# Separate path for the last edge block (v copy, repeat, second product), with reordered TensorE steps and VectorE tail

A Trainium2 kernel in raw Bass, reviewed for correctness before it was run.

## The reference

~~~python
import numpy as np
import jax
import jax.numpy as jnp
def _softmax(x, axis=-1):
    return jax.nn.softmax(x, axis=axis)
def _gelu(x):
    return jax.nn.gelu(x, approximate=True)
def _silu(x):
    return jax.nn.silu(x)
def _sigmoid(x):
    return jax.nn.sigmoid(x)
def _layernorm(x, axis=-1, eps=1e-05):
    m = jnp.mean(x, axis=axis, keepdims=True)
    v = jnp.var(x, axis=axis, keepdims=True)
    return (x - m) / jnp.sqrt(v + eps)
def _scatter_add(tgt, idx, src, axis=0):
    return tgt.at[idx].add(src)
def _segment_sum(src, seg, n):
    return jax.ops.segment_sum(src, seg, n)
kernel_name = 'mk_gnn_resnorm_d1_gnn_r32_1c1727'
def setup_inputs(seed: int=0):
    np.random.seed(seed)
    _w = jnp.asarray
    def _rec_inputs():
        import jax
        import jax.numpy as jnp
        _gk = jax.random.key(seed)
        x = -0.001812 + 1 * jax.random.normal(jax.random.fold_in(_gk, 1), (3125, 32), jnp.float32)
        _s = jax.random.randint(jax.random.fold_in(_gk, 2), (25000,), 0, 3125, jnp.int32)
        _d = jax.random.randint(jax.random.fold_in(_gk, 3), (25000,), 0, 3125, jnp.int32)
        _loop = jnp.arange(3125, dtype=jnp.int32)
        src = jnp.concatenate([_s, _d, _loop])
        dst = jnp.concatenate([_d, _s, _loop])
        _o = jnp.argsort(dst, stable=True)
        src = src[_o]
        dst = dst[_o]
        edge_attr_10 = jax.random.uniform(jax.random.fold_in(_gk, 12), (53125, 10), jnp.float32, 0.0, 0.999998)
        edge_attr_3 = 0.00158508 + 0.999651 * jax.random.normal(jax.random.fold_in(_gk, 13), (53125, 3), jnp.float32)
        edge_weight = jax.random.uniform(jax.random.fold_in(_gk, 14), (53125,), jnp.float32, 0.0, 0.999997)
        return (x, src, dst, edge_attr_10, edge_attr_3, edge_weight)
    x, src, dst, edge_attr_10, edge_attr_3, edge_weight = _rec_inputs()
    def _L0_gnn_setup():
        import jax, jax.numpy as jnp
        import numpy as np
        SQRT3 = 3.0 ** 0.5
        def _mlp(emb, w1, w2):
            h = jax.nn.relu(emb @ w1 / jnp.sqrt(jnp.float32(w1.shape[0])))
            return h @ w2 / jnp.sqrt(jnp.float32(w2.shape[0]))
        key = jax.random.key(seed)
        ks = jax.random.split(key, 10)
        N, E = (10000, 5000)
        x = jax.random.normal(ks[0], (N, 32), jnp.float32)
        edge_src = jax.random.randint(ks[1], (E,), 0, N)
        edge_dst = jax.random.randint(ks[2], (E,), 0, N)
        edge_vec = jax.random.normal(ks[3], (E, 3), jnp.float32)
        emb = jax.random.uniform(ks[4], (E, 10), jnp.float32)
        norm = jax.random.uniform(ks[5], (E,), jnp.float32)
        fc1_w1 = jax.random.normal(ks[6], (10, 16), jnp.float32)
        fc1_w2 = jax.random.normal(ks[7], (16, 512), jnp.float32)
        fc2_w1 = jax.random.normal(ks[8], (10, 16), jnp.float32)
        fc2_w2 = jax.random.normal(ks[9], (16, 384), jnp.float32)
        return dict(x=x, edge_src=edge_src, edge_dst=edge_dst, edge_vec=edge_vec, emb=emb, norm=norm, num_nodes=N, fc1_w1=fc1_w1, fc1_w2=fc1_w2, fc2_w1=fc2_w1, fc2_w2=fc2_w2)
    _L0_gnn_all = _L0_gnn_setup()
    _L0_gnn_in = {k: v for k, v in _L0_gnn_all.items() if k in ('fc1_w1', 'fc1_w2', 'fc2_w1', 'fc2_w2')}
    del _L0_gnn_all
    return {'x': x, 'src': src, 'dst': dst, 'edge_attr_10': edge_attr_10, 'edge_attr_3': edge_attr_3, 'edge_weight': edge_weight, 'L0_gnn_fc1_w1': _L0_gnn_in['fc1_w1'], 'L0_gnn_fc1_w2': _L0_gnn_in['fc1_w2'], 'L0_gnn_fc2_w1': _L0_gnn_in['fc2_w1'], 'L0_gnn_fc2_w2': _L0_gnn_in['fc2_w2']}
def reference(x, src, dst, edge_attr_10, edge_attr_3, edge_weight, L0_gnn_fc1_w1, L0_gnn_fc1_w2, L0_gnn_fc2_w1, L0_gnn_fc2_w2):
    import jax
    import jax.numpy as jnp
    def _L0_gnn_ref(x, edge_src, edge_dst, edge_vec, emb, norm, num_nodes, fc1_w1, fc1_w2, fc2_w1, fc2_w2):
        import jax, jax.numpy as jnp
        import numpy as np
        SQRT3 = 3.0 ** 0.5
        def _mlp(emb, w1, w2):
            h = jax.nn.relu(emb @ w1 / jnp.sqrt(jnp.float32(w1.shape[0])))
            return h @ w2 / jnp.sqrt(jnp.float32(w2.shape[0]))
        E = edge_vec.shape[0]
        r = edge_vec / jnp.linalg.norm(edge_vec, axis=1, keepdims=True)
        sh1 = SQRT3 * r
        xs, xd = (x[edge_src], x[edge_dst])
        s1 = jnp.concatenate([xs[:, :8], xd[:, :8]], axis=1)
        v1 = jnp.concatenate([xs[:, 8:].reshape(E, 8, 3), xd[:, 8:].reshape(E, 8, 3)], axis=1)
        w = _mlp(emb, fc1_w1, fc1_w2)
        Wss = w[:, 0:128].reshape(E, 16, 8)
        Wvv = w[:, 128:256].reshape(E, 16, 8)
        Wsv = w[:, 256:384].reshape(E, 16, 8)
        Wvs = w[:, 384:512].reshape(E, 16, 8)
        a1 = 1.0 / jnp.sqrt(32.0)
        vdot1 = jnp.einsum('euk,ek->eu', v1, sh1) / SQRT3
        s_t = a1 * (jnp.einsum('eu,euw->ew', s1, Wss) + jnp.einsum('eu,euw->ew', vdot1, Wvv))
        v_t = a1 * (jnp.einsum('eu,euw->ew', s1, Wsv)[:, :, None] * sh1[:, None, :] + jnp.einsum('euk,euw->ewk', v1, Wvs))
        w2 = _mlp(emb, fc2_w1, fc2_w2)
        Ass = w2[:, 0:64].reshape(E, 8, 8)
        Avv = w2[:, 64:128].reshape(E, 8, 8)
        Bss = w2[:, 128:192].reshape(E, 8, 8)
        Bvv = w2[:, 192:256].reshape(E, 8, 8)
        Csv = w2[:, 256:320].reshape(E, 8, 8)
        Cvs = w2[:, 320:384].reshape(E, 8, 8)
        a2 = 1.0 / jnp.sqrt(16.0)
        vdot2 = jnp.einsum('euk,ek->eu', v_t, sh1) / SQRT3
        scal = a2 * (jnp.einsum('eu,euw->ew', s_t, Ass) + jnp.einsum('eu,euw->ew', vdot2, Avv))
        gates = a2 * (jnp.einsum('eu,euw->ew', s_t, Bss) + jnp.einsum('eu,euw->ew', vdot2, Bvv))
        vecs = a2 * (jnp.einsum('eu,euw->ew', s_t, Csv)[:, :, None] * sh1[:, None, :] + jnp.einsum('euk,euw->ewk', v_t, Cvs))
        edge_out = jnp.concatenate([jnp.tanh(scal), (vecs * jnp.tanh(gates)[:, :, None]).reshape(E, 24)], axis=1)
        edge_out = edge_out * norm[:, None]
        return jax.ops.segment_sum(edge_out, edge_dst, num_segments=num_nodes)
    x = _layernorm(x + _L0_gnn_ref(x, src, dst, edge_attr_3, edge_attr_10, edge_weight, 3125, L0_gnn_fc1_w1, L0_gnn_fc1_w2, L0_gnn_fc2_w1, L0_gnn_fc2_w2), axis=-1)
    return x
_drawn_inputs = setup_inputs
def setup_inputs(seed=0):
    import zlib
    import numpy as np
    out = dict(_drawn_inputs(seed))
    spreads = {}
    factors = {}
    for name, (base, spread) in spreads.items():
        noise = np.random.default_rng([zlib.crc32(name.encode()), seed]).standard_normal(out[name].shape)
        drawn = base * np.exp(spread * noise) if base else spread * noise
        out[name] = jnp.asarray(drawn.astype(out[name].dtype))
    for name, factor in factors.items():
        out[name] = (out[name] * factor).astype(out[name].dtype)
    return out
~~~

## The kernel before

This version passed the check below.

Parts that the change does not touch are left out, as marked.

~~~python
import math
from contextlib import ExitStack
import concourse.bass as bass
from concourse import mybir
F32 = mybir.dt.float32
BF16 = mybir.dt.bfloat16
I32 = mybir.dt.int32
ALU = mybir.AluOpType
ACT = mybir.ActivationFunctionType
AX = mybir.AxisListType
N = 3125
E = 53125
D = 32
TE = 128
T = 4
BE = TE * T
NB = -(-E // BE)
EP = NB * BE
TILES = NB * T
WIN = 42
PARTS = 3
OH = 10
P = 125
NT = N // P
OC = 40
HID = 10
SB = 12
SUPERS = -(-NB // SB)
CHUNK = 32 * NT
CA = 16
CB = 4
KP = 5
TA = CA * T
HALVES = ((0, 13), (13, NT))
FIRST = 8
STRIPES = ((0, 112), (112, P))
SQRT3 = math.sqrt(3.0)
EPS = 1e-5
def program(nc, xp, xt, src_t, dst_t, dst_rows, base_col, bases_row, emb, vec_t, wgt, w1, w2a, w2b, out):
    ctx = ExitStack()
    with ctx:
        def sb(name, shape, dt=F32):
            return ctx.enter_context(nc.sbuf_tensor(name, shape, dt))
        def sem(name):
            return ctx.enter_context(nc.semaphore(name))
# ... lines 46 to 53 left out
        rank_c = sb("rank_c", [KP, WIN, PARTS])
        rank_high = sb("rank_high", [KP, WIN, PARTS], BF16)
        spread_s = sb("spread_s", [KP, WIN, PARTS])
        spread = sb("spread", [KP, WIN, PARTS], BF16)
        strip_sum = sb("strip_sum", [128, D])
        sel_w = sb("sel_w", [128, 8])
        sel_g = sb("sel_g", [128, 4, 8])
        of_group = sb("of_group", [128, 4])
        of_part = sb("of_part", [128, 4])
        sum_m = sb("sum_m", [128, 4, 8])
        rep_m = sb("rep_m", [128, 4, 16, 8], BF16)
        less = [sb(f"less{n}", [128, 128], BF16) for n in range(2)]
        w_first = sb("w_first", [96, 2, 128], BF16)
        w_f = sb("w_f", [128, 128])
        w_z = sb("w_z", [128, 2, D])
        no_rows = sb("no_rows", [WIN, PARTS, D], BF16)
        place_r = [sb(f"place{n}", [KP, CB * BE], BF16) for n in range(3)]
        src_i = sb("src_i", [128, TILES], I32)
        dst_i = sb("dst_i", [128, TILES], I32)
# ... lines 73 to 78 left out
        ext = sb("ext", [128, 1])
        misfits = sb("misfits", [1, 1], I32)
        e_dram = nc.dram_tensor("e_dram", (PARTS, NB * HID, BE), BF16, kind="Internal").ap()
        x_dram = nc.dram_tensor("x_dram", (N + WIN, PARTS, D), BF16, kind="Internal").ap()
        place_dram = nc.dram_tensor("place_dram", (KP, NB * BE), BF16, kind="Internal").ap()
# ... lines 84 to 91 left out
        fe_r = [sb(f"fe{n}", [128, T, 4, 32]) for n in range(2)]
        along_r = [sb(f"along{n}", [128, T, 3, 16]) for n in range(2)]
        f_r = [sb(f"f{n}", [128, BE]) for n in range(2)]
        h1_r = [sb(f"h1_{n}", [128, BE]) for n in range(2)]
        h2_r = [sb(f"h2_{n}", [128, BE]) for n in range(3)]
        p_s = sb("p_s", [128, 4, BE])
        z_s = sb("z_s", [128, 4, BE])
        u_r = [sb(f"u{n}", [128, BE]) for n in range(2)]
        v_s = sb("v_s", [128, BE], BF16)
        m1 = sb("m1", [128, T, 4, 16])
        m2 = sb("m2", [128, T, 2, 16])
        gsc = sb("gsc", [128, T, 16])
        m4 = sb("m4", [128, T, 3, 8])
        m5_r = [sb(f"m5_{n}", [128, T, 3, 8]) for n in range(2)]
        acc = sb("acc", [128, 4 * CHUNK])
        eo_all = sb("eo_all", [128, NB, T, OC])
        late = eo_all[:].rearrange("p b t c -> p (b t c)")
        at = [20 * T * OC]
        def early(rows, size):
# ... lines 111 to 131 left out
        dst_w = sb("dst_w", [128, T])
        eo_s = z_s[:, 0, 0:T * D].rearrange("p (t d) -> p t d", t=T)
        oh_w = z_s[:, 1:3, :].rearrange("p a e -> p (a e)")[:, 0:T * P].rearrange("p (t m) -> p t m", t=T)
        centre = sb("centre", [128, D])
        xt_n = sb("xt_n", [128, CHUNK])
# ... lines 137 to 139 left out
        ps = ctx.enter_context(nc.psum_tensor("ps", [128, 8, 512], F32))
        f_ps = ps[:, 4, :]
        s2_ps = ps[:, 5, :]
        h1_ps = ps[:, 5, :]
        rows_ps = ps[:, 4, 0:T * D].rearrange("p (t d) -> p t d", t=T)
        h2_ps = ps[:, 6, :]
        v_ps = ps[:, 7, :]
        node_bank = {NB - 3: 4, NB - 2: 5}
        oht_ps = ps[0:WIN * PARTS, 6, :]
        ohs_ps = ps[:, 4, T * D:T * D + T * WIN].rearrange("p (t m) -> p t m", t=T)
        turned_ps = ps[:, 7, :]
        last_ps = ps[:, 0, :]
        src_loaded = sem("src_loaded")
        xt_loaded = sem("xt_loaded")
# ... lines 154 to 162 left out
        weights_loaded = sem("weights_loaded")
        wgt_loaded = sem("wgt_loaded")
        nodes_loaded = sem("nodes_loaded")
        pool_consts = sem("pool_consts")
        zeroed = sem("zeroed")
        acc_zeroed = sem("acc_zeroed")
        setup_step = sem("setup_step")
        consts_ready = sem("consts_ready")
        rep_step = sem("rep_step")
        misfit_parts = sem("misfit_parts")
        misfit_sum = sem("misfit_sum")
        misfits_ready = sem("misfits_ready")
        warm_set = sem("warm_set")
        n2_ready = sem("n2_ready")
        r4_step = sem("r4_step")
        norm_ready = sem("norm_ready")
        x_part_ready = sem("x_part_ready")
        x_rest_ready = sem("x_rest_ready")
        x_stored = sem("x_stored")
# ... lines 182 to 209 left out
        p_done = sem("p_done")
        s1_step = sem("s1_step")
        v_step = sem("v_step")
        rep_done = sem("rep_done")
        z_done = sem("z_done")
# ... lines 215 to 243 left out
        STEPS = range(-5, NB + 1)
        @block.sync
        def _(sp):
# ... lines 247 to 305 left out
            load_places(1)
            sp.dma_start(w_z[:].rearrange("p n c -> p (n c)"), w2b).then_inc(weights_loaded, 16)
            sp.dma_start(wgt_s[:], wgt).then_inc(wgt_loaded, 16)
            sp.dma_start(dst_i[:], dst_t).then_inc(dst_loaded, 16)
# ... lines 310 to 436 left out
        def _(act):
# ... lines 438 to 445 left out
            def copy_f(m):
                act.wait_ge(f_turned, m + 1)
                if m >= 2:
                    act.wait_ge(g_done, m - 1)
                nc.scalar.copy(f_r[m % 2][:], f_ps).then_inc(f_copied, 1)
            def copy_u(k):
                act.wait_ge(s2_done, k + 1)
                if k >= 2:
                    act.wait_ge(tr_done, k - 1)
                nc.scalar.copy(u_r[k % 2][:], s2_ps).then_inc(u_ready, 1)
            def copy_sources(m):
                act.wait_ge(gathered[m % 4], 16 * T * (m // 4 + 1))
# ... lines 458 to 474 left out
            def part_of_v(m, n):
                act.wait_ge(s1_step, 3 * m + n + 1)
                nc.scalar.copy(v_s[:], v_ps).then_inc(v_step, 1)
            def hidden_1(m):
                act.wait_ge(h1_done, m + 1)
# ... lines 480 to 482 left out
            def hidden_2(m):
                act.wait_ge(h2_done, m + 1)
                if m >= 3:
                    act.wait_ge(z_done, m - 2)
                nc.scalar.activation(h2_r[m % 3][:], h2_ps, ACT.Relu, scale=1.0 / math.sqrt(10.0)).then_inc(h2_ready, 1)
            def part_of_emb(q, n):
                rows = min(SB, NB - SB * q) * HID
# ... lines 490 to 493 left out
                else:
                    act.wait_ge(e_rest_ready, q + 1)
                nc.scalar.copy(e_part[0:rows, n, :], (e_in if n == 0 else e_rest)[0:rows]).then_inc(e_part_ready, 1)
            def later_emb(i):
                if i >= 3 and i % SB == 3 and i // SB + 1 < SUPERS:
                    part_of_emb(i // SB + 1, 0)
                if i >= 4 and i % SB == 4 and i // SB + 1 < SUPERS:
                    part_of_emb(i // SB + 1, 1)
            def part_of_x(n):
                if n == 0:
                    act.wait_ge(xt_loaded, 32)
                else:
                    act.wait_ge(x_rest_ready, n)
                nc.scalar.copy(x_part[:, :, n, :], xt_s if n == 0 else x_rest).then_inc(x_part_ready, 1)
            act.dma_start(dst_row_i, dst_rows).then_inc(dst_rows_loaded, 16)
            act.dma_start(base_i[:], base_col).then_inc(dst_rows_loaded, 16)
# ... lines 510 to 513 left out
            act.wait_ge(place_ready, 1)
            nc.scalar.copy(place_part[:, 0, :], place_f).then_inc(place_step, 1)
            act.wait_ge(place_ready, 2)
            nc.scalar.copy(place_part[:, 1, :], place_sq).then_inc(place_step, 1)
            part_of_x(1)
            part_of_emb(0, 0)
# ... lines 520 to 524 left out
            act.dma_start(e_dram[:, 0:SB * HID, :].rearrange("n r e -> r n e"), e_part[0:SB * HID]).then_inc(e_stored, 16)
            copy_oht(0)
            act.wait_ge(emb_zeroed, 1)
            act.wait_ge(e_stored, 16)
            for first in (0, 32, 64):
                act.dma_start(emb_r[0][first:first + PARTS * HID], e_dram[:, 0:HID, :]).then_inc(emb_loaded[0], 16)
            for i in STEPS:
                if real(i):
                    hidden_2(i)
                if real(i):
                    part_of_v(i, 0)
                if real(i + 1):
                    hidden_1(i + 1)
                if real(i):
                    part_of_v(i, 1)
                if i == -1:
                    act.wait_ge(n2_ready, 2)
                    nc.scalar.activation(nrm_t[:, TA:TILES], n2_t[:, TA:TILES], ACT.Sqrt).then_inc(norm_ready, 1)
                if real(i + 3) and i < 2:
                    copy_sources(i + 3)
                if real(i + 3):
                    copy_rows(i + 3)
                if real(i + 3) and i >= 2:
                    copy_sources(i + 3)
                if real(i + 4):
                    copy_one_hot(i + 4)
                if real(i + 4) and i + 4 >= 1:
                    copy_oht(i + 4)
                if real(i):
                    part_of_v(i, 2)
                if real(i - 3):
                    tanhs(i - 3)
                if real(i - 1):
                    copy_u(i - 1)
                if real(i + 2):
                    copy_f(i + 2)
                later_emb(i)
            tanhs(NB - 2)
# ... lines 563 to 575 left out
        def _(dve):
# ... lines 577 to 581 left out
            def rest_of_x(n):
                dve.wait_ge(x_part_ready, n + 1)
                nc.vector.tensor_tensor(x_rest, xt_s if n == 0 else x_rest, x_part[:, :, n, :], ALU.subtract).then_inc(x_rest_ready, 1)
            def directions(step, first, end):
                part = slice(first, end)
                if step == 0:
                    dve.wait_ge(vect_loaded if first == 0 else vect_rest_loaded, 16)
                    return nc.vector.tensor_tensor(r4[:, part, 1:4], vt[:, part], vt[:, part], ALU.mult)
                if step == 1:
                    return nc.vector.tensor_reduce(n2_t[:, part], r4[:, part, 1:4], AX.X, ALU.add)
                if step == 2:
                    dve.wait_ge(norm_ready, 1 if first == 0 else 2)
                    return nc.vector.reciprocal(inv_t[:, part], nrm_t[:, part])
                if step == 3:
# ... lines 596 to 607 left out
            for n in range(3):
                last = nc.vector.memset(emb_r[n][:], 0.0)
            last.then_inc(emb_zeroed, 1)
            dve.wait_ge(pool_consts, 5)
            link(nc.vector.tensor_copy(rank[:], rank_i[:]))
# ... lines 613 to 621 left out
            rest_of_x(0)
            link(nc.vector.tensor_scalar(bad, place_f, float(WIN), None, ALU.is_ge))
            dve.wait_ge(place_step, 3)
            nc.vector.tensor_tensor(place_part[:, 2, :], place_sq, place_part[:, 1, :], ALU.subtract).then_inc(place_step, 1)
# ... lines 626 to 631 left out
            dve.wait_ge(misfit_sum, 1)
            nc.vector.tensor_copy(misfits[:], ps[0:1, 7, 0:1]).then_inc(misfits_ready, 1)
            link(nc.vector.tensor_tensor(rank_c[:], rank_c[:], rank_high[:], ALU.subtract))
            link(nc.vector.tensor_scalar(spread_s[:], rank[:], ident[0:KP, 0:1], 2.0, ALU.mult, ALU.mult))
            for row in (1, 2):
                link(nc.vector.tensor_scalar(spread_s[:], spread_s[:], ident[0:KP, row:row + 1], None, ALU.subtract))
            link(nc.vector.scalar_tensor_tensor(out=spread_s[:], in0=rank_high[:], scalar=ident[0:KP, 3:4], in1=spread_s[:],
                                                op0=ALU.mult, op1=ALU.add))
# ... lines 640 to 651 left out
            nc.vector.tensor_tensor(w_first[64:96], w1_s[64:96], w1_mid[64:96], ALU.subtract).then_inc(weights_ready, 1)
            link(nc.vector.tensor_scalar(w_f[:], w2a_s[:, 1, :], c1 * SQRT3, None, ALU.mult))
            nc.vector.scalar_tensor_tensor(out=w_f[:], in0=w2a_s[:, 0, :], scalar=c1, in1=w_f[:], op0=ALU.mult,
                                           op1=ALU.add).then_inc(weights_ready, 1)
            link(nc.vector.tensor_reduce(sel_w[:], ident[:].rearrange("p (j c) -> p c j", j=16), AX.X, ALU.add))
            link(nc.vector.memset(sum_m[:, 3:4, :], 0.0))
            nc.vector.tensor_copy(sum_m[:, 0:3, :], sel_w[:].unsqueeze(1).to_broadcast([128, 3, 8])).then_inc(consts_ready, 1)
            link(nc.vector.tensor_reduce(of_group[:], ident[:].rearrange("p (g c) -> p g c", g=4), AX.X, ALU.add))
            link(nc.vector.tensor_reduce(of_part[:], ident[:].rearrange("p (g n c) -> p n g c", g=4, n=4), AX.XY, ALU.add))
            nc.vector.tensor_scalar(less[1][:], ident[:], of_part[:, 2:3], -1.0, ALU.mult, ALU.mult).then_inc(rep_step, 1)
            link(nc.vector.tensor_tensor(of_part[:, 0:1], of_part[:, 0:1], of_part[:, 1:2], ALU.add))
            link(nc.vector.tensor_tensor(of_part[:, 1:2], of_part[:, 1:2], of_part[:, 2:3], ALU.add))
            link(nc.vector.tensor_tensor(of_part[:, 0:1], of_part[:, 0:1], of_part[:, 2:3], ALU.add))
            nc.vector.tensor_scalar(less[0][:], ident[:], of_part[:, 1:2], -1.0, ALU.mult, ALU.mult).then_inc(rep_step, 1)
            for g in range(4):
                link(nc.vector.tensor_scalar(sel_g[:, g, :], sel_w[:], of_group[:, g:g + 1], of_part[:, 0:1], ALU.mult, ALU.mult))
                nc.vector.tensor_copy(rep_m[:, g], sel_g[:, g, :].unsqueeze(1).to_broadcast([128, 16, 8])).then_inc(rep_step, 1)
            def late_constants():
                dve.wait_ge(weights_loaded, 48)
                link(nc.vector.tensor_scalar(w_z[:], w_z[:], c2, None, ALU.mult))
                nc.vector.tensor_scalar(w_z[:, 0, 16:24], w_z[:, 0, 16:24], SQRT3, None, ALU.mult).then_inc(weights_ready, 1)
                nc.vector.tensor_copy(iota[:], iota_i[:]).then_inc(consts_ready, 1)
                dve.wait_ge(dst_loaded, 16)
                nc.vector.tensor_copy(dst_f[:], dst_i[:]).then_inc(place_ready, 1)
                nc.vector.memset(acc[:], 0.0).then_inc(acc_zeroed, 1)
                link(nc.vector.tensor_reduce(strip_sum[:], ident[:].rearrange("p (g c) -> p c g", g=4), AX.X, ALU.add))
                nc.vector.tensor_scalar(centre[:], strip_sum[:], -1.0 / D, None, ALU.add).then_inc(consts_ready, 1)
            def products(m):
                dve.wait_ge(g_done, m + 1)
                dve.wait_ge(h1_ready, m + 1)
                nc.vector.tensor_tensor(p_s[:], ps[:, 0:4, :], h1_r[m % 2][:].unsqueeze(1).to_broadcast([128, 4, BE]),
                                        ALU.mult).then_inc(p_done, 1)
            def base_of(k):
                if k == 0:
                    dve.wait_ge(bases_loaded, 16)
                return dve.value_load(bases[0:1, k:k + 1], min_val=0, max_val=N - 1)
            def accumulate(k, base):
                dve.wait_ge(node_done, k + 1)
# ... lines 690 to 693 left out
                nodes = acc[:, bass.ds(base, WIN)]
                nc.vector.tensor_tensor(nodes, nodes, ps[:, node_bank.get(k, 6), 0:WIN], ALU.add).then_inc(acc_done, 1)
            def gated(k):
                gates = eo_all[:, k, :, 0:16]
                dve.wait_ge(tanh_done, k + 1)
                if k == 0:
                    dve.wait_ge(wgt_loaded, 16)
                nc.vector.tensor_tensor(gates, gates, wgt_s[:, T * k:T * k + T].unsqueeze(2).to_broadcast([128, T, 16]),
                                        ALU.mult).then_inc(weighed, 1)
            def outputs(k):
                dve.wait_ge(weighed, k + 1)
                nc.vector.tensor_tensor(eo_all[:, k, :, 16:OC].rearrange("p t (u k) -> p t k u", k=3), m5_r[k % 2][:],
                                        eo_all[:, k, :, 0:8].unsqueeze(2).to_broadcast([128, T, 3, 8]),
                                        ALU.mult).then_inc(eo_done, 1)
            def sum_along(m):
                dve.wait_ge(directed, m + 1)
                nc.vector.tensor_reduce(fe_r[m % 2][:, :, 0, 16:32], along_r[m % 2][:].rearrange("p t k u -> p t u k"), AX.X, ALU.add
                                        ).then_inc(along_done, 1)
            def products2(k):
                dve.wait_ge(rep_done, k + 1)
                dve.wait_ge(h2_ready, k + 1)
                nc.vector.tensor_tensor(z_s[:], ps[:, 0:4, :], h2_r[k % 3][:].unsqueeze(1).to_broadcast([128, 4, BE]),
                                        ALU.mult).then_inc(z_done, 1)
            def gates(k):
                dve.wait_ge(tr_done, k + 1)
                if k == 0:
                    dve.wait_ge(r4_ready, 1)
                if k == CA:
                    dve.wait_ge(r4_ready, 2)
                e_ps = (last_ps if k == NB - 1 else turned_ps).rearrange("p (t g c) -> p t g c", t=T, g=4)
                r = r4[:, T * k:T * k + T, 1:4].unsqueeze(3).to_broadcast([128, T, 3, 8])
                nc.vector.tensor_tensor(m4[:], e_ps[:, :, 0:1, 16:24].to_broadcast([128, T, 3, 8]), r,
                                        ALU.mult).then_inc(vec_step, 1)
                r = r4[:, T * k:T * k + T, :].unsqueeze(3).to_broadcast([128, T, 4, 16])
                nc.vector.tensor_tensor(m1[:], e_ps[:, :, :, 0:16], r, ALU.mult).then_inc(fin_step, 1)
                dve.wait_ge(vec_step, k + 1)
# ... lines 730 to 735 left out
            for i in STEPS[:-1]:
                if real(i):
                    products(i)
                if real(i - 3):
                    gates(i - 3)
                if real(i - 1):
                    products2(i - 1)
                if real(i - 5):
                    base = base_of(i - 5)
                if real(i - 4):
                    gated(i - 4)
                if real(i - 5):
                    accumulate(i - 5, base)
                if real(i - 3):
                    gate_sums(i - 3)
                if real(i - 4):
                    outputs(i - 4)
                if real(i + 2):
                    sum_along(i + 2)
                if i == 0:
                    late_constants()
                for step, at_step in enumerate((-2, -2, 0, 0, 0, 1, 1, 1)):
                    if i == at_step:
                        if step >= 1 and step != 2:
                            dve.wait_ge(r4_step, step if step < 2 else step - 1)
                        ins = directions(step, TA, TILES)
                        if step == 1:
                            ins.then_inc(n2_ready, 1)
                        elif step == 7:
                            ins.then_inc(r4_ready, 1)
                        else:
                            ins.then_inc(r4_step, 1)
            o, a, b, c, d = range(NB - 5, NB)
            flag = dve.value_load(misfits[0:1, 0:1], min_val=0, max_val=EP)
            bases_of = {k: base_of(k) for k in (o, a, b)}
            gated(a)
            outputs(a)
            gates(b)
            products2(d)
            gate_sums(b)
            gates(c)
            gated(b)
            gate_sums(c)
            outputs(b)
            accumulate(o, bases_of[o])
            bases_of.update((k, base_of(k)) for k in (c, d))
            gates(d)
            dve.wait_ge(tanh_done, NB - 1)
            gate_sums(d)
            accumulate(a, bases_of[a])
            gated(c)
            outputs(c)
            accumulate(b, bases_of[b])
            gated(d)
            outputs(d)
            accumulate(c, bases_of[c])
            accumulate(d, bases_of[d])
            with dve.If(flag):
                dve.wait_ge(acc_done, NB)
                dve.wait_ge(place_ready, 3)
                nc.vector.memset(acc[:], 0.0).then_inc(fb_step, 1)
                dve.wait_ge(fb_step, 1)
                with dve.Fori(0, NB) as i:
# ... lines 799 to 803 left out
                    with dve.Fori(0, NT) as m:
                        nc.vector.tensor_tensor(oh_w, iota[:].unsqueeze(1).to_broadcast([128, T, P]),
                                                dst_w[:].unsqueeze(2).to_broadcast([128, T, P]), ALU.is_equal).then_inc(fb_oh, 1)
                        dve.wait_ge(fb_oh, i * NT + m + 1)
                        nc.vector.tensor_scalar(dst_w[:], dst_w[:], -float(P), None, ALU.add).then_inc(fb_step, 1)
                        dve.wait_ge(fb_mm, i * NT + m + 1)
                        nodes = acc[0:D, bass.ds(m * P, P)]
                        nc.vector.tensor_tensor(nodes, nodes, ps[0:D, 0, 0:P], ALU.add).then_inc(fb_step, 1)
                        dve.wait_ge(fb_step, i * (2 + 2 * NT) + m * 2 + 5)
                nc.vector.engine_nop().then_inc(sums_ready, 1)
# ... lines 814 to 846 left out
        def _(pe):
            def spread_places(m):
# ... lines 849 to 858 left out
                nc.tensor.matmul(oht_ps, spread[:].rearrange("p m n -> p (m n)"), place_r[(m // CB) % 3][:, first:first + BE],
                                 start=True, stop=True).then_inc(oht_spread, 1)
            def spread_edges(m):
                pe.wait_ge(place_loaded[(m // CB) % 3], 16 * (m // (3 * CB) + 1))
# ... lines 863 to 871 left out
                for t in range(T):
                    last = nc.tensor.matmul(ohs_ps[:, t, :], place_r[(m // CB) % 3][:, first + TE * t:first + TE * t + TE],
                                            spread[:, :, 0], start=True, stop=True)
                last.then_inc(ohs_spread, 1)
            def turn_features(m):
                pe.wait_ge(along_done, m + 1)
                pe.wait_ge(rows_copied, min(m + 2, NB))
                pe.wait_ge(ohs_ready, min(m + 3, NB))
                for t in range(T):
                    last = nc.tensor.transpose(f_ps[:, TE * t:TE * t + TE],
                                               fe_r[m % 2][:, t].rearrange("p g c -> p (g c)"), ident[:])
                last.then_inc(f_turned, 1)
            def sum_1(m):
                pe.wait_ge(p_done, m + 1)
                if m == 0:
                    pe.wait_ge(consts_ready, 1)
                    pe.wait_ge(rep_step, 6)
                if m >= 3:
                    pe.wait_ge(e_free, m - 2)
                for g in range(4):
                    last = nc.tensor.matmul(v_ps[32 * g:32 * g + 32], sum_m[:].rearrange("p n c -> p (n c)"), p_s[:, g, :],
                                            start=True, stop=True)
                last.then_inc(s1_step, 1)
            def less_part(m, n):
                pe.wait_ge(v_step, 3 * m + n + 1)
                nc.tensor.matmul(v_ps, less[n][:], v_s[:], start=False, stop=True, skip_group_check=True).then_inc(s1_step, 1)
            def sum_2(k):
                pe.wait_ge(z_done, k + 1)
                if k == 0:
                    pe.wait_ge(weights_ready, 4)
                    pe.wait_ge(consts_ready, 3)
                pe.wait_ge(h1_ready, min(k + 3, NB))
                if k + 2 >= NB:
                    pe.wait_ge(u_ready, k)
                for g in range(4):
                    last = nc.tensor.matmul(s2_ps[32 * g:32 * g + 32], w_z[:, min(g, 1), :], z_s[:, g, :],
                                            start=True, stop=True)
                last.then_inc(s2_done, 1)
            def over_nodes(k):
                pe.wait_ge(eo_done, k + 1)
                if k == NB - 3:
                    pe.wait_ge(f_copied, NB)
                elif k == NB - 2:
                    pe.wait_ge(u_ready, NB)
                elif k == NB - 1:
                    pe.wait_ge(acc_done, NB - 3)
                elif k + 6 > NB:
                    pe.wait_ge(acc_done, k)
                pe.wait_ge(h2_ready, min(k + 6, NB))
                bank = node_bank.get(k, 6)
                for t in range(T):
                    last = nc.tensor.matmul(ps[32 * t:32 * t + 32, bank, 0:WIN], eo_all[:, k, t, 8:OC], ohs_r[k % OH][:, t, :],
                                            start=True, stop=True)
                last.then_inc(node_done, 1)
            def repeat(k):
                pe.wait_ge(p_done, min(k + 2, NB))
                pe.wait_ge(v_step, 3 * k + 3)
                for g in range(4):
                    last = nc.tensor.matmul(ps[:, g, :], rep_m[32 * g:32 * g + 32, g].rearrange("p j c -> p (j c)"), v_s[32 * g:32 * g + 32],
                                            start=True, stop=True)
                last.then_inc(rep_done, 1)
            def rows(m):
                pe.wait_ge(window_loaded[m % 3], 16 * (m // 3 + 1))
                pe.wait_ge(oht_copied, m + 1)
                if m == 1:
                    pe.wait_ge(rows_copied, 1)
                if m >= 2:
                    pe.wait_ge(f_copied, m - 1)
                for t in range(T):
                    last = nc.tensor.matmul(rows_ps[:, t, :], oht_r[m % 2][:, TE * t:TE * t + TE], window_r[m % 3][:],
                                            start=True, stop=True)
                last.then_inc(rows_done, 1)
            def turn(k):
                pe.wait_ge(u_ready, k + 1)
                bank = 0 if k == NB - 1 else 7
                if k < NB - 1:
                    pe.wait_ge(v_step, 3 * min(k + 3, NB))
                if 1 <= k < NB - 1:
                    pe.wait_ge(e_free, k)
                for t in range(T):
                    last = nc.tensor.transpose(ps[:, bank, TE * t:TE * t + TE], u_r[k % 2][:, TE * t:TE * t + TE], ident[:])
                last.then_inc(tr_done, 1)
            def hidden_1(m):
                pe.wait_ge(emb_loaded[m % 3], 48 * (m // 3 + 1))
                if m >= 3:
                    pe.wait_ge(u_ready, m - 2)
                nc.tensor.matmul(h1_ps, w_first[:, 0, :], emb_r[m % 3][:], start=True, stop=True).then_inc(h1_done, 1)
            def hidden_2(m):
                pe.wait_ge(oht_copied, min(m + 4, NB))
                if m + 3 >= NB:
                    pe.wait_ge(acc_done, m - 5)
                nc.tensor.matmul(h2_ps, w_first[:, 1, :], emb_r[m % 3][:], start=True, stop=True).then_inc(h2_done, 1)
            def first_layer(m):
                pe.wait_ge(f_copied, m + 1)
                if m >= 2:
                    pe.wait_ge(z_done, m - 1)
                for g in range(4):
                    last = nc.tensor.matmul(ps[:, g, :], w_f[32 * g:32 * g + 32], f_r[m % 2][32 * g:32 * g + 32],
                                            start=True, stop=True)
                last.then_inc(g_done, 1)
            def misfits_of_all():
                pe.wait_ge(pool_consts, 5)
                pe.wait_ge(misfit_parts, 1)
                nc.tensor.matmul(ps[0:1, 7, 0:1], ext[0:NB], ones[0:NB], start=True, stop=True).then_inc(misfit_sum, 1)
            def keep_warm(n):
                for _ in range(n):
                    nc.tensor.matmul(ps[:, 1, 0:128], ident[:], ident[:], start=True, stop=True)
            def nodes_themselves(h, pair):
                pe.wait_ge(nodes_loaded, 16)
                pe.wait_ge(consts_ready, 3)
                for g in pair:
                    nc.tensor.matmul(ps[32 * g:32 * g + 32, 2 + h, 0:CHUNK // 2], centre[32 * g:32 * g + 32],
                                     xt_n[32 * g:32 * g + 32, h * CHUNK // 2:(h + 1) * CHUNK // 2], start=True, stop=False)
            for i in STEPS:
                if i == -4:
                    pe.wait_ge(pool_consts, 5)
                    keep_warm(12)
                    misfits_of_all()
                    pe.wait_ge(misfits_ready, 1)
                    flag = pe.value_load(misfits[0:1, 0:1], min_val=0, max_val=EP)
                    spread_places(0)
                if real(i - 1):
                    repeat(i - 1)
                if real(i):
                    hidden_2(i)
                if real(i):
                    sum_1(i)
                if real(i - 5):
                    over_nodes(i - 5)
                if real(i + 4):
                    spread_edges(i + 4)
                if real(i + 3):
                    rows(i + 3)
                if i == -1:
                    pe.wait_ge(weights_ready, 3)
                    pe.wait_ge(misfits_ready, 1)
                if real(i + 1):
                    hidden_1(i + 1)
                if real(i + 1):
                    first_layer(i + 1)
                if real(i):
                    less_part(i, 0)
                if real(i + 4) and i + 4 >= 1:
                    spread_places(i + 4)
                if i == NB:
                    turn(i - 2)
                if real(i - 1):
                    sum_2(i - 1)
                if real(i):
                    less_part(i, 1)
                if real(i - 2) and i < NB:
                    turn(i - 2)
                if real(i + 2):
                    turn_features(i + 2)
            nodes_themselves(0, (0, 1))
            turn(NB - 1)
            over_nodes(NB - 4)
            over_nodes(NB - 3)
            nodes_themselves(0, (2, 3))
            nodes_themselves(1, (0, 1))
# ... lines 1032 to 1034 left out
            keep_warm(2)
            with pe.If(flag):
                with pe.Fori(0, NB) as i:
                    with pe.Fori(0, NT) as m:
                        pe.wait_ge(fb_oh, i * NT + m + 1)
                        for t in range(T):
                            last = nc.tensor.matmul(ps[0:D, 0, 0:P], eo_s[:, t, :], oh_w[:, t, :],
                                                    start=(t == 0), stop=(t == T - 1))
                        last.then_inc(fb_mm, 1)
            with pe.Else():
                pe.nop()
            pe.wait_ge(sums_ready, 1)
            for h in range(2):
                for g in range(4):
                    first = g * CHUNK + h * CHUNK // 2
                    last = nc.tensor.matmul(ps[32 * g:32 * g + 32, 2 + h, 0:CHUNK // 2], centre[:],
                                            acc[:, first:first + CHUNK // 2], start=False, stop=True)
            last.then_inc(nodes_summed, 1)
def kernel(x, src, dst, edge_attr_10, edge_attr_3, edge_weight,
           L0_gnn_fc1_w1, L0_gnn_fc1_w2, L0_gnn_fc2_w1, L0_gnn_fc2_w2):
# ... lines 1055 to 1058 left out
    def padded(a, fill):
        a = np.asarray(a)
        tail = np.empty((EP - E,) + a.shape[1:], a.dtype)
        tail[:] = fill
        return np.concatenate([a, tail])
# ... lines 1064 to 1073 left out
    w1[:, 0:PARTS * HID, 0] = np.tile(np.repeat(w11, 8, axis=1), (PARTS, 1))
    w1[:, 0:PARTS * HID, 1] = np.tile(np.repeat(w21, 8, axis=1), (PARTS, 1))
# ... lines 1076 to 1091 left out
    for name, a in given.items():
        a = np.ascontiguousarray(a)
        arrays[f"in_{name}"] = a
        args[name] = nc.dram_tensor(f"in_{name}", a.shape, mybir.dt.from_np(a.dtype), kind="ExternalInput").ap()
    args["out"] = nc.dram_tensor("out_y", (N, D), F32, kind="ExternalOutput").ap()
# ... lines 1097 to 1100 left out
~~~

## The change

The last block has nothing behind it to overlap with, so its three-part bf16 split of v is replaced by one fp32 copy `v_last` and an fp32 selection matrix `rep_last` that picks the first copy of v. Its second product goes into `p_s` instead of `z_s`, so it does not wait for the previous block's second sum. In the steady loop `less_part` moves ahead of `first_layer` and `sum_2` to shorten the v chain. The VectorE tail now starts with `gates(b)` and `products2(d)`, ahead of work that is less urgent.

~~~diff
--- before.py
+++ after.py
@@ -59,8 +59,9 @@
         sel_w = sb("sel_w", [128, 8])
         sel_g = sb("sel_g", [128, 4, 8])
         of_group = sb("of_group", [128, 4])
         of_part = sb("of_part", [128, 4])
+        first_copy = sb("first_copy", [128, 8])
         sum_m = sb("sum_m", [128, 4, 8])
         rep_m = sb("rep_m", [128, 4, 16, 8], BF16)
         less = [sb(f"less{n}", [128, 128], BF16) for n in range(2)]
         w_first = sb("w_first", [96, 2, 128], BF16)
@@ -97,8 +98,10 @@
         p_s = sb("p_s", [128, 4, BE])
         z_s = sb("z_s", [128, 4, BE])
         u_r = [sb(f"u{n}", [128, BE]) for n in range(2)]
         v_s = sb("v_s", [128, BE], BF16)
+        v_last = sb("v_last", [128, BE])
+        rep_last = sb("rep_last", [128, 16, 8])
         m1 = sb("m1", [128, T, 4, 16])
         m2 = sb("m2", [128, T, 2, 16])
         gsc = sb("gsc", [128, T, 16])
         m4 = sb("m4", [128, T, 3, 8])
@@ -168,8 +171,10 @@
         acc_zeroed = sem("acc_zeroed")
         setup_step = sem("setup_step")
         consts_ready = sem("consts_ready")
         rep_step = sem("rep_step")
+        last_selected = sem("last_selected")
+        v_last_copied = sem("v_last_copied")
         misfit_parts = sem("misfit_parts")
         misfit_sum = sem("misfit_sum")
         misfits_ready = sem("misfits_ready")
         warm_set = sem("warm_set")
@@ -530,13 +535,16 @@
                 act.dma_start(emb_r[0][first:first + PARTS * HID], e_dram[:, 0:HID, :]).then_inc(emb_loaded[0], 16)
             for i in STEPS:
                 if real(i):
                     hidden_2(i)
-                if real(i):
+                if i == NB - 1:
+                    act.wait_ge(s1_step, 3 * i + 1)
+                    nc.scalar.copy(v_last[:], v_ps).then_inc(v_last_copied, 1)
+                elif real(i):
                     part_of_v(i, 0)
                 if real(i + 1):
                     hidden_1(i + 1)
-                if real(i):
+                if real(i) and i < NB - 1:
                     part_of_v(i, 1)
                 if i == -1:
                     act.wait_ge(n2_ready, 2)
                     nc.scalar.activation(nrm_t[:, TA:TILES], n2_t[:, TA:TILES], ACT.Sqrt).then_inc(norm_ready, 1)
@@ -549,9 +557,9 @@
                 if real(i + 4):
                     copy_one_hot(i + 4)
                 if real(i + 4) and i + 4 >= 1:
                     copy_oht(i + 4)
-                if real(i):
+                if real(i) and i < NB - 1:
                     part_of_v(i, 2)
                 if real(i - 3):
                     tanhs(i - 3)
                 if real(i - 1):
@@ -658,8 +666,9 @@
             nc.vector.tensor_copy(sum_m[:, 0:3, :], sel_w[:].unsqueeze(1).to_broadcast([128, 3, 8])).then_inc(consts_ready, 1)
             link(nc.vector.tensor_reduce(of_group[:], ident[:].rearrange("p (g c) -> p g c", g=4), AX.X, ALU.add))
             link(nc.vector.tensor_reduce(of_part[:], ident[:].rearrange("p (g n c) -> p n g c", g=4, n=4), AX.XY, ALU.add))
             nc.vector.tensor_scalar(less[1][:], ident[:], of_part[:, 2:3], -1.0, ALU.mult, ALU.mult).then_inc(rep_step, 1)
+            link(nc.vector.tensor_scalar(first_copy[:], sel_w[:], of_part[:, 0:1], None, ALU.mult))
             link(nc.vector.tensor_tensor(of_part[:, 0:1], of_part[:, 0:1], of_part[:, 1:2], ALU.add))
             link(nc.vector.tensor_tensor(of_part[:, 1:2], of_part[:, 1:2], of_part[:, 2:3], ALU.add))
             link(nc.vector.tensor_tensor(of_part[:, 0:1], of_part[:, 0:1], of_part[:, 2:3], ALU.add))
             nc.vector.tensor_scalar(less[0][:], ident[:], of_part[:, 1:2], -1.0, ALU.mult, ALU.mult).then_inc(rep_step, 1)
@@ -675,8 +684,11 @@
                 nc.vector.tensor_copy(dst_f[:], dst_i[:]).then_inc(place_ready, 1)
                 nc.vector.memset(acc[:], 0.0).then_inc(acc_zeroed, 1)
                 link(nc.vector.tensor_reduce(strip_sum[:], ident[:].rearrange("p (g c) -> p c g", g=4), AX.X, ALU.add))
                 nc.vector.tensor_scalar(centre[:], strip_sum[:], -1.0 / D, None, ALU.add).then_inc(consts_ready, 1)
+            def select_last():
+                dve.wait_ge(rep_step, 6)
+                nc.vector.tensor_copy(rep_last[:], first_copy[:].unsqueeze(1).to_broadcast([128, 16, 8])).then_inc(last_selected, 1)
             def products(m):
                 dve.wait_ge(g_done, m + 1)
                 dve.wait_ge(h1_ready, m + 1)
                 nc.vector.tensor_tensor(p_s[:], ps[:, 0:4, :], h1_r[m % 2][:].unsqueeze(1).to_broadcast([128, 4, BE]),
@@ -711,9 +723,10 @@
                                         ).then_inc(along_done, 1)
             def products2(k):
                 dve.wait_ge(rep_done, k + 1)
                 dve.wait_ge(h2_ready, k + 1)
-                nc.vector.tensor_tensor(z_s[:], ps[:, 0:4, :], h2_r[k % 3][:].unsqueeze(1).to_broadcast([128, 4, BE]),
+                z = p_s if k == NB - 1 else z_s
+                nc.vector.tensor_tensor(z[:], ps[:, 0:4, :], h2_r[k % 3][:].unsqueeze(1).to_broadcast([128, 4, BE]),
                                         ALU.mult).then_inc(z_done, 1)
             def gates(k):
                 dve.wait_ge(tr_done, k + 1)
                 if k == 0:
@@ -751,8 +764,10 @@
                 if real(i - 4):
                     outputs(i - 4)
                 if real(i + 2):
                     sum_along(i + 2)
+                if i == 6:
+                    select_last()
                 if i == 0:
                     late_constants()
                 for step, at_step in enumerate((-2, -2, 0, 0, 0, 1, 1, 1)):
                     if i == at_step:
@@ -765,14 +780,14 @@
                             ins.then_inc(r4_ready, 1)
                         else:
                             ins.then_inc(r4_step, 1)
             o, a, b, c, d = range(NB - 5, NB)
-            flag = dve.value_load(misfits[0:1, 0:1], min_val=0, max_val=EP)
-            bases_of = {k: base_of(k) for k in (o, a, b)}
+            gates(b)
+            products2(d)
             gated(a)
             outputs(a)
-            gates(b)
-            products2(d)
+            bases_of = {k: base_of(k) for k in (o, a, b)}
+            flag = dve.value_load(misfits[0:1, 0:1], min_val=0, max_val=EP)
             gate_sums(b)
             gates(c)
             gated(b)
             gate_sums(c)
@@ -903,9 +918,9 @@
                 pe.wait_ge(h1_ready, min(k + 3, NB))
                 if k + 2 >= NB:
                     pe.wait_ge(u_ready, k)
                 for g in range(4):
-                    last = nc.tensor.matmul(s2_ps[32 * g:32 * g + 32], w_z[:, min(g, 1), :], z_s[:, g, :],
+                    last = nc.tensor.matmul(s2_ps[32 * g:32 * g + 32], w_z[:, min(g, 1), :], (p_s if k == NB - 1 else z_s)[:, g, :],
                                             start=True, stop=True)
                 last.then_inc(s2_done, 1)
             def over_nodes(k):
                 pe.wait_ge(eo_done, k + 1)
@@ -929,8 +944,16 @@
                 for g in range(4):
                     last = nc.tensor.matmul(ps[:, g, :], rep_m[32 * g:32 * g + 32, g].rearrange("p j c -> p (j c)"), v_s[32 * g:32 * g + 32],
                                             start=True, stop=True)
                 last.then_inc(rep_done, 1)
+            def repeat_last():
+                pe.wait_ge(z_done, NB - 1)
+                pe.wait_ge(v_last_copied, 1)
+                pe.wait_ge(last_selected, 1)
+                for g in range(4):
+                    last = nc.tensor.matmul(ps[:, g, :], rep_last[32 * g:32 * g + 32].rearrange("p j c -> p (j c)"),
+                                            v_last[32 * g:32 * g + 32], start=True, stop=True)
+                last.then_inc(rep_done, 1)
             def rows(m):
                 pe.wait_ge(window_loaded[m % 3], 16 * (m // 3 + 1))
                 pe.wait_ge(oht_copied, m + 1)
                 if m == 1:
@@ -943,10 +966,12 @@
                 last.then_inc(rows_done, 1)
             def turn(k):
                 pe.wait_ge(u_ready, k + 1)
                 bank = 0 if k == NB - 1 else 7
-                if k < NB - 1:
-                    pe.wait_ge(v_step, 3 * min(k + 3, NB))
+                if k < NB - 3:
+                    pe.wait_ge(v_step, 3 * (k + 3))
+                elif k < NB - 1:
+                    pe.wait_ge(v_last_copied, 1)
                 if 1 <= k < NB - 1:
                     pe.wait_ge(e_free, k)
                 for t in range(T):
                     last = nc.tensor.transpose(ps[:, bank, TE * t:TE * t + TE], u_r[k % 2][:, TE * t:TE * t + TE], ident[:])
@@ -989,9 +1014,9 @@
                     misfits_of_all()
                     pe.wait_ge(misfits_ready, 1)
                     flag = pe.value_load(misfits[0:1, 0:1], min_val=0, max_val=EP)
                     spread_places(0)
-                if real(i - 1):
+                if real(i - 1) and i < NB:
                     repeat(i - 1)
                 if real(i):
                     hidden_2(i)
                 if real(i):
@@ -1006,21 +1031,23 @@
                     pe.wait_ge(weights_ready, 3)
                     pe.wait_ge(misfits_ready, 1)
                 if real(i + 1):
                     hidden_1(i + 1)
+                if real(i) and i < NB - 1:
+                    less_part(i, 0)
                 if real(i + 1):
                     first_layer(i + 1)
-                if real(i):
-                    less_part(i, 0)
                 if real(i + 4) and i + 4 >= 1:
                     spread_places(i + 4)
-                if i == NB:
+                if real(i) and i < NB - 1:
+                    less_part(i, 1)
+                if i >= NB - 1:
                     turn(i - 2)
+                if i == NB - 1:
+                    repeat_last()
                 if real(i - 1):
                     sum_2(i - 1)
-                if real(i):
-                    less_part(i, 1)
-                if real(i - 2) and i < NB:
+                if real(i - 2) and i < NB - 1:
                     turn(i - 2)
                 if real(i + 2):
                     turn_features(i + 2)
             nodes_themselves(0, (0, 1))
~~~

## The check

The check is the build for the chip, then a run in the instruction-level simulator with its race detector on. The run must end, and the outputs must be finite and agree with the reference within bounds. The ways it can end:

A. it passes
B. a data race: two accesses to the same memory (SBUF, PSUM or DRAM) that nothing orders, a PSUM bank conflict among them
C. a semaphore race: a wait that different increments can meet, or an increment or clear that is not ordered with a wait and can change what the wait sees
D. deadlock or hang: instructions wait on each other for ever, whether the build finds the cycle, the simulator stops, or the run times out
E. NaN or inf turns up in an output or on the way
F. wrong values: finite, but they differ from the reference by more than the check allows
G. a read of memory that was never written or still holds another tile's data, or an access out of bounds
H. the build refuses the kernel: no space, an operand or instruction that the hardware rules do not allow, or a check of the builder such as low-precision accumulation
I. the chip stops the program with an error

## The review, before the run

With 53125 edges and 512 per block, NB = 104. The last block is 103, and the steps run from -5 to 104.

**Counts.**
- `v_step` now ends at 3·103 = 309. `repeat(102)` waits for 309. `turn(100)` waits for 3·103 = 309. `turn(101)` and `turn(102)` wait for `v_last_copied` instead, so no visible wait asks for 310 to 312.
- `s1_step` ends at 310, and the ScalarE copy waits for `3 * i + 1` = 310.
- `rep_done` still reaches 104, because `repeat_last` replaces `repeat(103)`. `z_done` and `tr_done` keep their totals.
- `turn` runs once per block: steps up to 102 take the late call, 103 and 104 the early call, and `turn(103)` follows the loop.

**Bank 7.** `sum_1(103)` waits for `e_free` 101 and then writes `v_ps`. ScalarE copies it to `v_last`. `turn(101)` overwrites the bank only after `v_last_copied`. `turn(102)` waits for `e_free` 102, which is `gates(b)`. In the steady loop all three v parts are still read before `turn(i-2)`, through `3 * (k + 3)`. Nothing else writes the bank between `sum_1` and the accumulating `less_part` matmuls.

**Banks 0 to 3.** `repeat_last` waits for `z_done` 103, so `products2(102)` has finished reading. `products2(d)` waits for `rep_done` 104. `nodes_themselves` and `turn(103)` follow `sum_2(103)`, which waits for `z_done` 104.

**p_s used again.** `products2(d)` overwrites what `sum_1(103)` reads. The chain is `sum_1` → `s1_step` → `v_last` copy → `v_last_copied` → `repeat_last` → `rep_done` → `products2(d)`, which is ordered. `sum_2(102)` comes after `repeat_last`, but it reads `z_s`, which `products2(d)` no longer touches. `sum_2(103)` selects `p_s` under the same condition as the writer.

**Selection matrix.** `first_copy` is taken before `of_part[:, 0:1]` is widened. It is therefore 1 where p%8 == c and (p//8)%4 == 0. Each group's matmul gives out[(j,c)] = v_last[32g+c], the full fp32 v that `sum_m` leaves in copy 0. `link` orders the read before the overwrite. `rep_last` and `v_last` are fully written and both fp32, like `w_f` with `f_r`. `select_last` waits for `rep_step` 6, exactly the six increments made, and `last_selected` guards the TensorE read.

**Deadlock, steady loop.** `less_part(i,0)` before `first_layer(i+1)` needs ScalarE's `hidden_2(i)` and `part_of_v(i,0)`. These need `h2_done`, `z_done` i-2 and `sum_1(i)`, all earlier. `rows(i+3)` already made TensorE wait for `copy_f(i+1)`, near the end of the previous ScalarE step. `less_part(i,1)` needs `hidden_1(i+1)` and `less_part(i,0)`, both issued before it. `copy_oht(i+4)` is fed by `spread_places(i+4)`, still ahead.

**Deadlock, tail.**
- `gates(b)` needs `turn(101)`, which needs `u_ready` 102, `v_last_copied` and `e_free` 101. All of these come from earlier work.
- `products2(d)` needs `repeat_last`, which needs `products2(102)` from VectorE step 103.
- `turn(102)` needs `copy_u(102)`, hence `sum_2(102)`, already issued.
- `over_nodes(99)` needs `outputs(99)` and `accumulate(98)`, both in VectorE step 103.

**Tail buffers.** `gates(b)` before `gated(a)` and `outputs(a)` repeats the steady order. `gated(a)` still precedes `gate_sums(b)`, so the tanh inputs stay protected. `m5_r` alternates, and `outputs(o)` has already been issued. Moving the `value_load` calls changes no data.

**Space.** The change adds about 2.6 KiB per partition and two semaphores. The visible buffers come to roughly 147 KiB against about 208 KiB usable.

**Least trusted place.** The omitted lines could hold a wait on the old final `v_step` or `s1_step` count, another use of `setup_step`, or an alias of `p_s`. None of the visible code suggests one. Next is the coupling of `first_layer(i+1)` to ScalarE's `later_emb(i-1)`, whose producer is not shown but should not depend on that matmul.

A 0.86, B 0.04, C 0.01, D 0.04, E 0.005, F 0.025, G 0.005, H 0.01, I 0.005.

Forecast: A.

## The result

The version passed the check. It also gave the right result on a Trainium2 chip.

## An earlier try

An earlier version of this change failed with a data race:

~~~text
RaceCondition: Single-core race (core 0)
WRITE(z_s) without proper synchronization with prior op READ(z_s) which is PE instruction #4240, but this WRITE is only synchronized with PE instructions through #4239.
Prior Instruction I-22976 :  PE Matmult wait:S[u_ready]>=102 out=[dt.float32@ps_set+2560:[[4096, 32], [1, 512]]] in=[dt.float32@z_s_set:[[2048, 128], [1, 512]], dt.float32@w_z_set:[[64, 128], [1, 32]]] start_tensor_calc=True stop_tensor_calc=True tile_size=(128, 32) tile_position=(0, 0) 
Current Instruction I-15211 : DVE TensorTensor wait:S[h2_ready]>=104 out=[dt.float32@z_s_set:[[2048, 128], [1, 2048]]] in=[dt.float32@ps_set:[[4096, 128], [1, 2048]], dt.float32@h2_1_set:[[512, 128], [0, 4], [1, 512]]] op=AluOpType.mult  update:S[z_done]++1
~~~

From that version to this one:

~~~diff
--- before.py
+++ after.py
@@ -718,19 +718,20 @@
                                         eo_all[:, k, :, 0:8].unsqueeze(2).to_broadcast([128, T, 3, 8]),
                                         ALU.mult).then_inc(eo_done, 1)
             def sum_along(m):
                 dve.wait_ge(directed, m + 1)
                 nc.vector.tensor_reduce(fe_r[m % 2][:, :, 0, 16:32], along_r[m % 2][:].rearrange("p t k u -> p t u k"), AX.X, ALU.add
                                         ).then_inc(along_done, 1)
             def products2(k):
                 dve.wait_ge(rep_done, k + 1)
                 dve.wait_ge(h2_ready, k + 1)
-                nc.vector.tensor_tensor(z_s[:], ps[:, 0:4, :], h2_r[k % 3][:].unsqueeze(1).to_broadcast([128, 4, BE]),
+                z = p_s if k == NB - 1 else z_s
+                nc.vector.tensor_tensor(z[:], ps[:, 0:4, :], h2_r[k % 3][:].unsqueeze(1).to_broadcast([128, 4, BE]),
                                         ALU.mult).then_inc(z_done, 1)
             def gates(k):
                 dve.wait_ge(tr_done, k + 1)
                 if k == 0:
                     dve.wait_ge(r4_ready, 1)
                 if k == CA:
                     dve.wait_ge(r4_ready, 2)
                 e_ps = (last_ps if k == NB - 1 else turned_ps).rearrange("p (t g c) -> p t g c", t=T, g=4)
                 r = r4[:, T * k:T * k + T, 1:4].unsqueeze(3).to_broadcast([128, T, 3, 8])
@@ -912,19 +913,19 @@
             def sum_2(k):
                 pe.wait_ge(z_done, k + 1)
                 if k == 0:
                     pe.wait_ge(weights_ready, 4)
                     pe.wait_ge(consts_ready, 3)
                 pe.wait_ge(h1_ready, min(k + 3, NB))
                 if k + 2 >= NB:
                     pe.wait_ge(u_ready, k)
                 for g in range(4):
-                    last = nc.tensor.matmul(s2_ps[32 * g:32 * g + 32], w_z[:, min(g, 1), :], z_s[:, g, :],
+                    last = nc.tensor.matmul(s2_ps[32 * g:32 * g + 32], w_z[:, min(g, 1), :], (p_s if k == NB - 1 else z_s)[:, g, :],
                                             start=True, stop=True)
                 last.then_inc(s2_done, 1)
             def over_nodes(k):
                 pe.wait_ge(eo_done, k + 1)
                 if k == NB - 3:
                     pe.wait_ge(f_copied, NB)
                 elif k == NB - 2:
                     pe.wait_ge(u_ready, NB)
                 elif k == NB - 1:
~~~

## Which parts matter

Each of these was run through the same check:

- the change without its part at lines 947 to 1022 (from `if k < NB - 1:`) of the kernel before: deadlocked ("DeadlockException: Deadlock detected! / simulate(): machine quiescent with 10 timeline(s) still parked — deadlock: /   core 0 I-11415: parked on SemWait { wait: SyncWait { sync_type: semaphore, id: 174, ant_name: Some("s2_done"), wait_mode: sem_ge_imm, wait_value: Some(103), wait_reg: None }, receive_overhead_ns: 4 }")

## Why

With NB = 104, the last block is 103 and the TensorE steps run to 104. An earlier try and one run with a part left out bear directly on two of the risky places.

**Buffer of the last second product.** The earlier try wrote it to `z_s` and raced. In TensorE step 103 the new order is `turn(101)`, `repeat_last()`, `sum_2(102)`. `rep_done` reaches 104 on the last matmul of `repeat_last`, one instruction before `sum_2(102)` first reads `z_s`. This matches the message: the reader is #4240, and the write is synchronized through #4239. The reader waits for `u_ready` 102, the value `sum_2` computes for k = 102. The writer waits for `h2_ready` 104 and reads `h2_1`, and 103 % 3 is 1.

In the kernel before, `repeat(103)` stood in step 104, after `sum_2(102)`, so its `rep_done` also covered those reads. Moving it earlier removed that cover.

**Why `p_s` is free.** Its last readers are the matmuls of `sum_1(103)`. Their `s1_step` reaches 310, and ScalarE then makes `v_last` and raises `v_last_copied`. `repeat_last` waits for that, and `products2(103)` waits for `rep_done` 104. No later `products` call writes `p_s`. `sum_2(103)` picks `p_s` by the same test, `k == NB - 1`. Changing only the writer or only the reader would feed it old data (not run).

**Counts of `v_step`.** ScalarE now stops at 3 · 103 = 309. With the part at lines 947 to 1022 left out, TensorE keeps the old calls and waits, and the run deadlocked on `s2_done` 103. In that order `less_part(103, 0)` stands before `sum_2(102)` and waits for `v_step` 310, which nothing raises. `sum_2(102)` therefore never issues. The only visible waiter for `s2_done` 103 is ScalarE's `copy_u(102)`. The message names one of ten parked timelines, so TensorE's place is read from the code.

In the version that passed, `turn(100)` waits for exactly 309, and `turn(101)` and `turn(102)` wait for `v_last_copied`. Extending the first formula to k = 101 would ask for 312 (not run).

**Bank 7.** `sum_1(103)` writes it, ScalarE copies it to `v_last`, and `turn(101)` writes it again. Only `pe.wait_ge(v_last_copied, 1)` holds that transpose behind the copy. Without it the transpose could meet the read (not run).

**Banks 0 to 3.** `repeat_last` waits for `z_done` 103. That is the end of `products2(102)`. `sum_1(103)`, ahead of it on TensorE, waits for `p_done` 104, the end of `products(103)`, so both reads are over by then.

**Numbers.** `first_copy` is computed before `of_part[:, 0:1]` is widened to three parts. It selects one of the three equal copies that `sum_m` makes. Placed after the additions, it would select all three and triple v (not run). Block 103 holds 389 real edges, so the result depends on this path.

**Not settled.** The left-out part contains the waits, the reordering and the call of `repeat_last`, so the runs do not separate them. The VectorE tail order and the early `less_part` were not run alone. Nothing shown tells whether the `If(flag)` fallback, which uses parts of `z_s`, was taken. The speed is not shown either.

## On a chip

A simulator pass alone leaves open the real timing of engines that share a PSUM bank. The Trainium skill's "PSUM — Partial Sum Buffer" page says overlapping accesses by two engines to one bank and quadrant raise an error and can give wrong data. Here the result states that this version also gave the right result on a Trainium2 chip, though nothing shown gives the number of chip runs.

## The review in hindsight

The forecast of a pass was right. The step that decided it is the one on `p_s`: "`sum_2(102)` comes after `repeat_last`, but it reads `z_s`, which `products2(d)` no longer touches." That is the ordering that broke the earlier try, and the review followed the replacement buffer back to its last reader, `sum_1(103)`, through `v_last_copied` and `rep_done`.

The count work was also right. It found that `v_step` ends at 309 and stated that no visible wait asks for more. The run with the TensorE part left out deadlocked, as a leftover wait for 310 would make it.

The review put its least trust in left-out lines and in the coupling to `later_emb`; nothing shown found a fault in either.

## What to carry to other kernels

When a producer step moves earlier in an engine's order, its semaphore stops covering the steps it has moved ahead of. List what those steps read and write, and check every consumer that relied on the old position before it reuses a buffer. When a loop's last trip takes a special path, recompute the final value of each semaphore that path no longer raises, and check every remaining wait, on any engine, against it.
